# A change to a kernel

A Trainium2 kernel in Tile. Each change is traced through the code before it is run; then its result is given, and at the end why.

## The inputs

From the reference program:

~~~python
kernel_name = 'mk_perceiver_d1_seqx_r2_02f293'
~~~

The reference program's inputs, by name, type and shape:

~~~text
x: float32 [16, 64, 512]
ctx_768: float32 [16, 512, 384]
L0_xattn_Wq: float32 [512, 512]
L0_xattn_Wk: float32 [384, 512]
L0_xattn_Wv: float32 [384, 512]
L0_xattn_Wo: float32 [512, 512]
L0_xattn_bo: float32 [512]
L0_attn_Wq: float32 [512, 512]
L0_attn_Wk: float32 [512, 512]
L0_attn_Wv: float32 [512, 512]
L0_attn_Wf: float32 [16, 512]
L0_attn_Wg1: float32 [32, 512]
L0_attn_Wg2: float32 [512, 32]
L0_attn_ln_w: float32 [512]
L0_attn_Wo: float32 [512, 512]
L0_ffn_gate_w: float32 [512, 8]
L0_ffn_w1: float32 [8, 512, 2048]
L0_ffn_b1: float32 [8, 2048]
L0_ffn_w2: float32 [8, 2048, 512]
L0_ffn_b2: float32 [8, 512]
~~~

## The kernel

This version passes the check below.

~~~python
import math
from contextlib import ExitStack
import concourse.bass as bass
import concourse.tile as tile
from concourse import mybir
from concourse.masks import make_identity, make_upper_triangular
from concourse._compat import with_exitstack
F32 = mybir.dt.float32
F32R = mybir.dt.float32r
I32 = mybir.dt.int32
U32 = mybir.dt.uint32
BF16 = mybir.dt.bfloat16
AF = mybir.ActivationFunctionType
ALU = mybir.AluOpType
AX = mybir.AxisListType
PSUM = bass.MemoryType.PSUM
DRAM = bass.MemoryType.DRAM
P = 128
NB, NQ, D = 16, 64, 512
NL, DC = 512, 384
NH, HD = 8, 64
T = NB * NQ
NT = T // P
KD = D // P
KC = DC // P
KL = NL // P
EPS = 1e-5
NE, NF = 8, 2048
CAPS = [336, 304, 288, 272, 264, 256, 256, 256]
NOVER = -(-(T - min(CAPS)) // P)
SE = T + P
RING = 12
RAW = 6
S4 = 23
S3 = 8
S2 = 11
NPAD = 2
LEAD = 1
FAR = float(1 << 20)
def f32(ap):
    return ap.bitcast(F32)
@with_exitstack
def block(
    ctx: ExitStack,
    tc: tile.TileContext,
    x, ctxT, ctxN, wq, wk, wv, wo, bo,
    gq, gk, gv, wgf, wg2, lnw, go,
    gate, w1, w2, b12,
    out,
):
    nc = tc.nc
    const = ctx.enter_context(tc.tile_pool(name="const", bufs=1))
    dram = ctx.enter_context(tc.tile_pool(name="dram", bufs=1, space=DRAM))
    small = ctx.enter_context(tc.tile_pool(name="small", bufs=3))
    ident = const.tile([P, P], F32, tag="ident", name="ident")
    make_identity(nc, ident)
    mhalf = const.tile([P, 1], F32, tag="mhalf", name="mhalf")
    nc.gpsimd.memset(mhalf, -0.5)
    def lo_of(lo, src, hi, eng=None):
        (eng or nc.vector).tensor_tensor(lo, src, f32(hi), ALU.subtract)
    def mm3(ps, sh, sl, mh, ml, first, last):
        nc.tensor.matmul(ps, sh, mh, start=first, stop=False)
        nc.tensor.matmul(ps, sh, ml, start=False, stop=False)
        nc.tensor.matmul(ps, sl, mh, start=False, stop=last)
    def layernorm(dst, src, eps, key):
        st = small.tile([P, 6], F32, tag="ln_st", name=f"ln_st_{key}")
        nc.vector.bn_stats(st, src)
        mv = small.tile([P, 2], F32, tag="ln_mv", name=f"ln_mv_{key}")
        nc.vector.bn_aggr(mv, st)
        rs = small.tile([P, 1], F32, tag="ln_rs", name=f"ln_rs_{key}")
        nc.gpsimd.tensor_scalar(rs, mv[:, 1:2], eps, None, ALU.add)
        nc.gpsimd.tensor_tensor(rs, rs, mhalf, ALU.pow)
        nc.vector.tensor_scalar(dst, src, mv[:, 0:1], rs, ALU.subtract, ALU.mult)
    iotap = const.tile([P, 2], F32, tag="iotap", name="iotap")
    nc.gpsimd.iota(iotap, pattern=[[0, 2]], base=0, channel_multiplier=1, allow_small_or_imprecise_dtypes=True)
    iota8 = const.tile([P, NE], F32, tag="iota8", name="iota8")
    nc.gpsimd.iota(iota8, pattern=[[1, NE]], base=0, channel_multiplier=0, allow_small_or_imprecise_dtypes=True)
    estart = const.tile([P, NE], F32, tag="estart", name="estart")
    nc.gpsimd.tensor_scalar(estart, iota8, float(SE), None, ALU.mult)
    tri = const.tile([P, P], BF16, tag="tri", name="tri")
    make_upper_triangular(nc, tri, val=1.0, diag=False)
    ones = const.tile([P, P], BF16, tag="ones", name="ones")
    nc.gpsimd.memset(ones, 1.0)
    run = const.tile([P, NE], BF16, tag="run", name="run")
    nc.gpsimd.memset(run, 0.0)
    euler = const.tile([P, 1], F32, tag="euler", name="euler")
    nc.gpsimd.memset(euler, math.e)
    cap = const.tile([P, 64], F32, tag="cap", name="cap")
    nc.gpsimd.memset(cap, 0.0)
    for b in range(2):
        nc.gpsimd.affine_select(
            out=cap[64 * b:64 * b + 64, :], in_=cap[64 * b:64 * b + 64, :], compare_op=ALU.is_ge,
            fill=-1e30, base=0, pattern=[[1, 64]], channel_multiplier=-1)
    reset = const.tile([16, 2, 64], F32, tag="reset", name="reset")
    nc.gpsimd.memset(reset, 1.0)
    nc.gpsimd.memset(reset[:, :, 0:1], 0.0)
    lw = const.tile([P, KD], F32, tag="lw", name="lw")
    nc.sync.dma_start(lw, lnw)
    a_d = [dram.tile([4, P, KC, 512], F32, tag=f"a_d{g}", name=f"a_d{g}") for g in range(4)]
    xs_d = [dram.tile([P, 2, D], F32, tag=f"xs_d{t}", name=f"xs_d{t}") for t in range(NT)]
    x1_d = [dram.tile([P, D], F32, tag=f"x1_d{t}", name=f"x1_d{t}") for t in range(NT)]
    dc_d = [dram.tile([P, 16, 64], F32, tag=f"dc_d{t}", name=f"dc_d{t}") for t in range(NT)]
    g_d = [dram.tile([96, P], F32, tag=f"g_d{t}", name=f"g_d{t}") for t in range(NT)]
    f_d = [dram.tile([2, 16, 64], F32, tag=f"f_d{t}", name=f"f_d{t}") for t in range(NT)]
    xn_d = dram.tile([T, D], F32, tag="xn_d", name="xn_d")
    tab_d = dram.tile([NE * SE, 4], F32, tag="tab_d", name="tab_d")
    main = ctx.enter_context(ExitStack())
    ring = main.enter_context(tc.tile_pool(name="ring", bufs=RING))
    rawp = main.enter_context(tc.tile_pool(name="rawp", bufs=RAW))
    pool3 = main.enter_context(tc.tile_pool(name="pool3", bufs=S3))
    pool4 = main.enter_context(tc.tile_pool(name="pool4", bufs=S4))
    pool2 = main.enter_context(tc.tile_pool(name="pool2", bufs=S2))
    psum = main.enter_context(tc.tile_pool(name="psum", bufs=2, space=PSUM))
    def s4(shape, dt, name):
        return pool4.tile(shape, dt, tag="s4", name=name)
    def s3(shape, dt, name):
        return pool3.tile(shape, dt, tag="s3", name=name)
    def s2(shape, dt, name):
        return pool2.tile(shape, dt, tag="s2", name=name)
    def pst(shape, name):
        return psum.tile(shape, F32, tag="t", name=name, bufs=2)
    def psu(shape, name):
        return psum.tile(shape, F32, tag="u", name=name, bufs=2)
    def psw(shape, name):
        return psum.tile(shape, F32, tag="w", name=name, bufs=4)
    turn = [0]
    def split(hi, lo, raw, pool_share=0):
        nc.scalar.copy(hi, raw)
        turn[0] += 1
        on_pool = pool_share and turn[0] % pool_share == 0
        lo_of(lo, raw, hi, nc.gpsimd if on_pool else nc.vector)
    def stream(src, key, n=512, pool_share=0, scale=None, room=None):
        if room is None:
            c = ring.tile([P, 2, n], F32R, tag="ring", name=f"c_{key}")
        else:
            c = room([P, 2, n], F32R, f"c_{key}")
        r = rawp.tile([P, 512], F32, tag="raw", name=f"r_{key}")
        nc.sync.dma_start(r[:, 0:n], src)
        if scale is not None:
            nc.vector.tensor_scalar(r[:, 0:n], r[:, 0:n], scale, None, ALU.mult)
        split(c[:, 0, 0:n], c[:, 1, 0:n], r[:, 0:n], pool_share)
        return c
    gw = const.tile([P, KD, NE], F32, tag="gw", name="gw")
    GT = 256
    NG = T // GT
    def normed(g):
        xs = [s4([P, KD, GT], F32R, f"pxs_{g}_{i}") for i in range(2)]
        for u in range(GT // P):
            t = g * (GT // P) + u
            xt = s2([P, D], F32, f"pxt_{t}")
            nc.sync.dma_start(xt, x[t * P:(t + 1) * P, :])
            layernorm(xt, xt, EPS, f"a{t}")
            pt = pst([P, KD, P], f"ppt_{t}")
            for k in range(KD):
                nc.tensor.transpose(pt[:, k, :], xt[:, k * P:(k + 1) * P], ident)
            cs = slice(u * P, (u + 1) * P)
            nc.scalar.copy(xs[0][:, :, cs], pt)
            lo_of(xs[1][:, :, cs], pt, xs[0][:, :, cs])
        return xs
    def queries(g, xs):
        qd = [s4([P, 4, GT], F32R, f"qd_{g}_{i}") for i in range(2)]
        ql = [s4([64, 4, GT], F32R, f"ql_{g}_{i}") for i in range(2)]
        for j in range(4):
            pq = psu([P, GT], f"pq_{g}_{j}")
            js = slice(j * P, (j + 1) * P)
            for k in range(KD):
                mm3(pq, wqc[k][:, 0, js], wqc[k][:, 1, js], xs[0][:, k, :], xs[1][:, k, :], k == 0, k == KD - 1)
            for u in range(2):
                i, h = j // 2, 2 * (j % 2) + u
                src = pq[64 * u:64 * u + 64, :]
                nc.scalar.mul(qd[i][0:64, h, :], src, 0.125)
                nc.scalar.mul(qd[i][64:128, h, :], src, 0.125)
                nc.vector.scalar_tensor_tensor(
                    ql[i][:, h, :], src, 0.125, f32(qd[i][0:64, h, :]), ALU.mult, ALU.subtract)
        return qd, ql
    def fold(g, qd, ql, chunks=range(KC)):
        nb = GT // NQ
        for c in chunks:
            st = [s4([P, 2, NH, NQ], F32, f"ast_{g}_{c}_{i}") for i in range(2)]
            cs = slice(c * P, (c + 1) * P)
            for h in range(0, NH, 2):
                pa = psw([P, 2, nb, NQ], f"pa_{g}_{c}_{h}")
                for u in range(2):
                    pf = pa[:, u].rearrange("p b q -> p (b q)")
                    i, hh = (h + u) // 4, (h + u) % 4
                    nc.tensor.matmul(pf, stk[h + u][:, cs], qd[i][:, hh, :], start=True, stop=False)
                    nc.tensor.matmul(pf, stk[h + u][0:64, cs], ql[i][:, hh, :], start=False, stop=True)
                for i in range(2):
                    dst = st[i][:, :, h:h + 2, :].rearrange("p b h q -> p h b q")
                    src = pa[:, :, 2 * i:2 * i + 2, :]
                    if i or h == 0:
                        nc.vector.tensor_copy(dst, src)
                    else:
                        nc.scalar.copy(dst, src)
            for i in range(2):
                nc.sync.dma_start(
                    a_d[g][2 * i:2 * i + 2, :, c, :].rearrange("b p f -> p b f"),
                    st[i].rearrange("p b h q -> p b (h q)"))
    xs = [normed(0)]
    wqc = [stream(wq[:, k, :], f"wq{k}") for k in range(KD)]
    stk = []
    for h in range(NH):
        r = rawp.tile([P, 512], F32, tag="raw", name=f"rawk_{h}")
        nc.sync.dma_start(r[:, 0:DC], wk[:, h, :])
        if h % 2 == 0:
            pair = s4([P, 2, DC], F32R, f"stk_{h}")
        w = pair[:, h % 2, :]
        nc.scalar.copy(w, r[:, 0:DC])
        lo_of(w[64:128, :], r[64:128, 0:DC], w[64:128, :])
        stk.append(w)
    qq = []
    for g in range(NG):
        if g + 1 < NG:
            xs.append(normed(g + 1))
        qq.append(queries(g, xs[g]))
        if g > 0:
            fold(g - 1, *qq[g - 1])
    def load(b, part):
        if b >= NB:
            return
        if part == 0:
            ins[b] = [], [], []
        aa, tt, nn = ins[b]
        if part < KC:
            c = part
            aa.append(stream(a_d[b // 4][b % 4, :, c, :], f"a{b}_{c}"))
            tt.append(stream(ctxT[b, :, c, :], f"t{b}_{c}"))
        else:
            for l in range(KL):
                nn.append(stream(ctxN[b, :, l, :], f"n{b}_{l}", DC, 1, room=s3))
    def resident(src, n, tag):
        ws = []
        for i in range(n):
            w = s4([P, 2, 512], F32R, f"{tag}_{i}")
            r = rawp.tile([P, 512], F32, tag="raw", name=f"raw_{tag}_{i}")
            nc.sync.dma_start(r, src[:, i, :])
            split(w[:, 0, :], w[:, 1, :], r)
            ws.append(w)
        return ws
    def scores(b, hp, aa, tt):
        pss = psu([P, NL], f"s_{b}_{hp}")
        hs = slice(hp * P, (hp + 1) * P)
        for c in range(KC):
            mm3(pss, aa[c][:, 0, hs], aa[c][:, 1, hs], tt[c][:, 0, :], tt[c][:, 1, :], c == 0, c == KC - 1)
        nm = small.tile([P, 1], F32, tag="nm", name=f"nm_{b}_{hp}")
        nc.vector.tensor_reduce(nm, pss, AX.X, ALU.max, negate=True)
        p = s2([P, NL], F32, f"p_{b}_{hp}")
        sm = small.tile([P, 1], F32, tag="sm", name=f"sm_{b}_{hp}")
        nc.scalar.activation(p, pss, AF.Exp, bias=nm, accum_out=sm)
        ri = small.tile([P, 1], F32, tag="ri", name=f"ri_{b}_{hp}")
        nc.vector.reciprocal(ri, sm)
        nc.vector.tensor_scalar(p, p, ri, None, ALU.mult)
        return p
    def transp(b, hp, p, pt):
        pp = pst([P, KL, P], f"t_{b}_{hp}")
        for l in range(KL):
            nc.tensor.transpose(pp[:, l, :], p[:, l * P:(l + 1) * P], ident)
        hs = slice(hp * P, (hp + 1) * P)
        for i in range(2):
            ls = slice(2 * i, 2 * i + 2)
            nc.scalar.copy(pt[i][0][:, :, hs], pp[:, ls, :])
            lo_of(pt[i][1][:, :, hs], pp[:, ls, :], pt[i][0][:, :, hs])
    def ctx_av(b, c, nn, pt, o):
        po = psw([P, NH, NQ], f"o_{b}_{c}")
        pf = po.rearrange("p h q -> p (h q)")
        cs = slice(c * P, (c + 1) * P)
        for l in range(KL):
            mm3(pf, nn[l][:, 0, cs], nn[l][:, 1, cs], pt[l // 2][0][:, l % 2, :], pt[l // 2][1][:, l % 2, :], l == 0, l == KL - 1)
        nc.scalar.copy(o[0][:, :, b % 2, :], po)
        lo_of(o[1][:, :, b % 2, :], po, o[0][:, :, b % 2, :])
    def value_fold(t, oo):
        at = s4([P, 2, KD, P], F32R, f"at_{t}")
        for jj in range(2):
            pv = psw([P, 2, 2, P], f"v_{t}_{jj}")
            for ju in range(2):
                j = 2 * jj + ju
                js = slice(j * P, (j + 1) * P)
                o = pv[:, ju, :, :].rearrange("p a b -> p (a b)")
                for c in range(KC):
                    mh, ml = (oo[c][i][:, 2 * j:2 * j + 2, :, :].rearrange("p h b q -> p (h b q)") for i in range(2))
                    mm3(o, wvs[c][:, 0, js], wvs[c][:, 1, js], mh, ml, c == 0, c == KC - 1)
            for u in range(2):
                us = slice(64 * u, 64 * u + 64)
                js = slice(2 * jj, 2 * jj + 2)
                nc.scalar.copy(at[us, 0, js, :], pv[us, :, u, :])
                lo_of(at[us, 1, js, :], pv[us, :, u, :], at[us, 0, js, :])
        return at
    def project(t, at):
        xt = s2([P, D], F32, f"x_{t}")
        nc.sync.dma_start(xt, x[t * P:(t + 1) * P, :])
        bt = s2([P, D], F32, f"bo_{t}")
        nc.sync.dma_start(bt, bo.partition_broadcast(P))
        nc.gpsimd.tensor_tensor(xt, xt, bt, ALU.add)
        pw = psw([P, D], f"pw_{t}")
        for k in range(KD):
            mm3(pw, at[:, 0, k, :], at[:, 1, k, :], wos[k][:, 0, :], wos[k][:, 1, :], k == 0, k == KD - 1)
        nc.vector.tensor_tensor(xt, pw, xt, ALU.add)
        nc.sync.dma_start(x1_d[t], xt)
        xn = s2([P, D], F32, f"xn_{t}")
        layernorm(xn, xt, EPS, f"b{t}")
        return xn
    def spread(t, xn):
        pt = pst([P, KD, P], f"tx1_{t}")
        for k in range(KD):
            nc.tensor.transpose(pt[:, k, :], xn[:, k * P:(k + 1) * P], ident)
        xs = s4([P, 2, KD, P], F32R, f"xs_{t}")
        nc.scalar.copy(xs[:, 0], pt)
        lo_of(xs[:, 1], pt, xs[:, 0])
        nc.sync.dma_start(xs_d[t], f32(xs).rearrange("p i k q -> p i (k q)"))
        return xs
    def decays(t, xs):
        pf = psw([48, P], f"pf_{t}")
        for k in range(KD):
            mm3(pf, wgs[:, 0, k, :], wgs[:, 1, k, :], xs[:, 0, k, :], xs[:, 1, k, :], k == 0, k == KD - 1)
        g1 = small.tile([96, P], F32R, tag="g1", name=f"g1_{t}", bufs=3)
        for i in range(3):
            nc.scalar.copy(g1[32 * i:32 * i + 32, :], pf[0:32, :])
        lo_of(g1[64:96, :], pf[0:32, :], g1[64:96, :])
        nc.sync.dma_start(g_d[t], f32(g1))
        az = small.tile([16, P], F32, tag="az", name=f"az_{t}", bufs=1)
        nc.scalar.activation(az, pf[32:48, :], AF.Abs)
        nc.scalar.activation(az, az, AF.Exp, scale=-1.0)
        nc.scalar.activation(az, az, AF.Ln, bias=1.0)
        nc.vector.scalar_tensor_tensor(az, pf[32:48, :], 0.0, az, ALU.min, ALU.subtract)
        fc = small.tile([16, P], F32, tag="fc", name=f"fc_{t}", bufs=2)
        nc.vector.tensor_tensor_scan(fc, reset.rearrange("h b t -> h (b t)"), az, 0.0, ALU.mult, ALU.add)
        nc.sync.dma_start(f_d[t].rearrange("b h t -> h b t"), fc.rearrange("h (b t) -> h b t", b=2))
        fb = s4([P, 16, 64], F32, f"fb_{t}")
        for b in range(2):
            nc.sync.dma_start(fb[64 * b:64 * b + 64].rearrange("p h t -> p (h t)"),
                              f_d[t][b].rearrange("h t -> (h t)").partition_broadcast(64))
        return fc, fb
    def decay_mask(t, fc, fb):
        nc.gpsimd.tensor_tensor(fb, fb, cap.unsqueeze(1).to_broadcast([P, 16, 64]), ALU.add)
    def decay_matrix(t, fc, fb):
        pft = psw([P, 16], f"pft_{t}")
        nc.tensor.transpose(pft, fc, ident[0:16, 0:16])
        fs = small.tile([P, 16], F32, tag="fs", name=f"fs_{t}")
        nc.vector.tensor_copy(fs, pft)
        nc.vector.tensor_tensor(fb, fb, fs.unsqueeze(2).to_broadcast([P, 16, 64]), ALU.subtract)
    def decay_exp(t, fc, fb):
        nc.scalar.activation(fb, fb, AF.Exp)
        nc.sync.dma_start(dc_d[t], fb)
    ins = {}
    for i in range(4):
        load(0, i)
    wgs = const.tile([P, 2, KD, 48], F32R, tag="wgs", name="wgs")
    rg = rawp.tile([P, KD, 48], F32, tag="raw", name="raw_wg")
    nc.sync.dma_start(rg, wgf)
    split(wgs[:, 0], wgs[:, 1], rg)
    prev = oo = None
    todo = []
    def later(when, fn):
        todo.append((when, fn))
    def due(when):
        for item in [i for i in todo if i[0] <= when]:
            todo.remove(item)
            item[1]()
    def finish(t, b, oo):
        box = {}
        def put(key, fn):
            def go():
                box[key] = fn()
            return go
        later((b, 1), put("at", lambda: value_fold(t, oo)))
        later((b, 2), put("xn", lambda: project(t, box["at"])))
        w = b + 1 if t < NT - 2 else b + 1 if t < NT - 1 else NB + 3
        later((w, 0), put("xs", lambda: spread(t, box["xn"])))
        w = w if t < NT - 2 else NB + 4
        later((w, 1), put("f", lambda: decays(t, box["xs"])))
        later((w, 3), lambda: decay_mask(t, *box["f"]))
        later((w + 1, 0), lambda: decay_matrix(t, *box["f"]))
        later((w + 1, 2), lambda: decay_exp(t, *box["f"]))
    box = {}
    puts = []
    def sparse_tiles(i, *names):
        for nm in names:
            z = s4([P, 8, 2, 64], F32, f"{nm}{i}")
            nc.gpsimd.memset(z, 0.0)
            pads[nm, i] = z
    def halves(t):
        return [(b, slice(64 * b, 64 * b + 64)) for b in range(2)]
    def front(t):
        def pad(n):
            return pads[n, t % 2]
        def fetch():
            xs = s4([P, 2, KD, P], F32R, f"gxs_{t}")
            nc.gpsimd.dma_start(xs.rearrange("p i k q -> p i (k q)"), xs_d[t])
            g1 = small.tile([96, P], F32R, tag="g1", name=f"gg1_{t}", bufs=3)
            nc.gpsimd.dma_start(g1, g_d[t])
            box["xs", t] = xs
            box["g1", t] = g1
        def dense(name):
            xs = box["xs", t]
            pm = psw([P, D], f"p{name}_{t}")
            for k in range(KD):
                w = glw[name][k]
                mm3(pm, xs[:, 0, k, :], xs[:, 1, k, :], w[:, 0, :], w[:, 1, :], k == 0, k == KD - 1)
            return pm
        def keys():
            pk = dense("gk")
            ks = s2([P, D], F32, f"ks_{t}")
            nc.scalar.activation(ks, pk, AF.Silu)
            k2 = s2([P, D], F32, f"k2_{t}")
            nc.vector.tensor_tensor(k2, ks, ks, ALU.mult)
            ss = small.tile([P, 16], F32, tag="ss", name=f"ss_{t}")
            nc.vector.tensor_reduce(ss, k2.rearrange("p (h e) -> p h e", h=16), AX.X, ALU.add)
            nc.vector.tensor_scalar(ss, ss, 1e-24, None, ALU.max)
            nc.gpsimd.tensor_tensor(ss, ss, mhalf.to_broadcast([P, 16]), ALU.pow)
            kv = ks.rearrange("p (h e) -> p h e", h=16)
            nc.gpsimd.tensor_tensor(kv, kv, ss.unsqueeze(2).to_broadcast([P, 16, 32]), ALU.mult)
            box["ks", t] = ks
        def queries():
            pq = dense("gq")
            qs = s2([P, D], F32, f"qs_{t}")
            nc.scalar.activation(qs, pq, AF.Silu)
            box["qs", t] = qs
        def values():
            dst = pad("vp")
            pm = dense("gv")
            for b, bs in halves(t):
                nc.scalar.activation(dst[bs, :, b, :], pm[bs].rearrange("p (j e) -> p j e", j=8), AF.Silu)
        def gates():
            pg = psw([P, D], f"pg_{t}")
            nc.tensor.matmul(pg, box["g1", t], box["w2s"], start=True, stop=True)
            th = s2([P, 8, 2, 32], F32, f"gth_{t}")
            nc.scalar.activation(th.rearrange("p j h e -> p (j h e)"), pg, AF.Tanh, scale=0.5)
            box["th", t] = th
        return [fetch, keys, queries, values, gates]
    def middle(t):
        def pad(n):
            return pads[n, t % 2]
        def fetch():
            dc = s4([P, 16, 64], F32, f"dc_{t}")
            nc.sync.dma_start(dc, dc_d[t])
            box["dc", t] = dc
        def turn(src, n):
            pt = pst([P, 4, P], f"{n}_{t}")
            for j in range(4):
                nc.tensor.transpose(pt[:, j, :], src[:, j * P:(j + 1) * P], ident)
            return pt
        def turn_q():
            qt = pad("qt").rearrange("p (j u) h t -> p j u h t", u=2)
            pt = turn(box["qs", t], "tq")
            for u in range(2):
                for b in range(2):
                    for h in range(2):
                        rs = slice(64 * b + 32 * h, 64 * b + 32 * h + 32)
                        src = pt[64 * u + 32 * h:64 * u + 32 * h + 32, :, 64 * b:64 * b + 64]
                        if h:
                            nc.scalar.copy(qt[rs, :, u, h, :], src)
                        else:
                            nc.vector.tensor_copy(qt[rs, :, u, h, :], src)
        def turn_k():
            kt = pad("kt").rearrange("p (j u) b t -> p j u b t", u=2)
            pt = turn(box["ks", t], "tk")
            for u in range(2):
                for b, bs in halves(t):
                    src = pt[64 * u:64 * u + 64, :, 64 * b:64 * b + 64]
                    if u:
                        nc.vector.tensor_copy(kt[bs, :, u, b, :], src)
                    else:
                        nc.scalar.copy(kt[bs, :, u, b, :], src)
        def weigh(s):
            kt, dc, qt = pad("kt"), box["dc", t], pad("qt")
            pss = psu([P, 4, P], f"ps_{t}_{s}")
            for j in range(4):
                i = 4 * s + j
                nc.tensor.matmul(pss[:, j, :], kt[:, i].rearrange("p b t -> p (b t)"), qt[:, i].rearrange("p h t -> p (h t)"), start=True, stop=True)
            pa = s2([P, 4, P], F32, f"pa_{t}_{s}")
            nc.vector.tensor_tensor(pa, pss, dc[:, 8 * s:8 * s + 8, :].rearrange("p (j h) t -> p j (h t)", h=2), ALU.mult)
            box["pa", t, s] = pa
        def values(s):
            th, pa, vp = box["th", t], box["pa", t, s], pad("vp")
            if s == 0:
                box["o2", t] = s2([P, 8, 2, 32], F32, f"o2_{t}")
            o2 = box["o2", t]
            po = psu([P, 4, 2, 64], f"po_{t}_{s}")
            for j in range(4):
                i = 4 * s + j
                nc.tensor.matmul(po[:, j].rearrange("p b e -> p (b e)"), pa[:, j, :],
                                 vp[:, i].rearrange("p b e -> p (b e)"), start=True, stop=True)
            for b, bs in halves(t):
                for h in range(2):
                    nc.vector.scalar_tensor_tensor(
                        o2[bs, 4 * s:4 * s + 4, h, :], th[bs, 4 * s:4 * s + 4, h, :], 1.0,
                        po[64 * h:64 * h + 64, :, b, 32 * h:32 * h + 32], ALU.add, ALU.mult)
            if s:
                o = o2.rearrange("p j h e -> p (j h e)")
                layernorm(o, o, 4 * EPS, f"c{t}")
        return [fetch, turn_q, turn_k, lambda: (weigh(0), weigh(1)), lambda: (values(0), values(1))]
    def back(t):
        def turn_o():
            o = box["o2", t].rearrange("p j h e -> p (j h e)")
            pt = pst([P, KD, P], f"to_{t}")
            for k in range(KD):
                nc.tensor.transpose(pt[:, k, :], o[:, k * P:(k + 1) * P], ident)
            ot = s4([P, 2, KD, P], F32R, f"ot_{t}")
            nc.scalar.copy(ot[:, 0], pt)
            lo_of(ot[:, 1], pt, ot[:, 0])
            box["ot", t] = ot
            x1 = s2([P, D], F32, f"x1_{t}")
            nc.sync.dma_start(x1, x1_d[t])
            box["x1", t] = x1
        def close():
            ot, x1 = box["ot", t], box["x1", t]
            pw = psw([P, D], f"pw2_{t}")
            for k in range(KD):
                w = glw["go"][k]
                mm3(pw, ot[:, 0, k, :], ot[:, 1, k, :], w[:, 0, :], w[:, 1, :], k == 0, k == KD - 1)
            nc.vector.tensor_tensor(x1, pw, x1, ALU.add)
            nc.sync.dma_start(out[t * P:(t + 1) * P, :], x1)
            xe = s2([P, D], F32, f"xe_{t}")
            layernorm(xe, x1, EPS, f"d{t}")
            nc.sync.dma_start(xn_d[t * P:(t + 1) * P, :], xe)
            box["xe", t] = xe
        return [turn_o, close]
    def route(t):
        def turn_x():
            xe = box["xe", t]
            pt = pst([P, KD, P], f"tx_{t}")
            for k in range(KD):
                nc.tensor.transpose(pt[:, k, :], xe[:, k * P:(k + 1) * P], ident)
            xt = s2([P, KD, P], F32, f"xt_{t}")
            nc.scalar.copy(xt, pt)
            box["xt", t] = xt
        def choose():
            xt = box["xt", t]
            pl = psw([P, NE], f"pl_{t}")
            for k in range(KD):
                nc.tensor.matmul(pl, xt[:, k, :], gw[:, k, :], start=k == 0, stop=k == KD - 1)
            lg = small.tile([P, NE], F32, tag="lg", name=f"lg_{t}")
            nc.vector.tensor_copy(lg, pl)
            v8 = small.tile([P, 8], F32, tag="v8", name=f"v8_{t}")
            nc.vector.max(v8, lg)
            i8 = small.tile([P, 8], U32, tag="i8", name=f"i8_{t}")
            nc.vector.max_index(i8, v8, lg)
            ix = small.tile([P, 2], F32, tag="ix", name=f"ix_{t}")
            nc.vector.tensor_copy(ix, i8[:, 0:2])
            mk = small.tile([P, 2, NE], F32, tag="mk", name=f"mk_{t}")
            for i in range(2):
                nc.vector.tensor_scalar(mk[:, i, :], iota8, ix[:, i:i + 1], None, ALU.is_equal)
            ms = small.tile([P, NE], BF16, tag="ms", name=f"ms_{t}")
            nc.vector.tensor_tensor(ms, mk[:, 0, :], mk[:, 1, :], ALU.add)
            box["mk", t] = v8, mk, ms
        def place():
            v8, mk, ms = box["mk", t]
            pp = psw([P, NE], f"pp_{t}")
            nc.tensor.matmul(pp, tri, ms, start=True, stop=False)
            nc.tensor.matmul(pp, ones, run, start=False, stop=True)
            pb = small.tile([P, NE], F32, tag="pb", name=f"pb_{t}")
            nc.vector.tensor_tensor(pb, pp, estart, ALU.add)
            sl = small.tile([P, 2, NE], F32, tag="sl", name=f"sl_{t}")
            nc.vector.tensor_tensor(sl, mk, pb.unsqueeze(1).to_broadcast([P, 2, NE]), ALU.mult)
            sf = small.tile([P, 2], F32, tag="sf", name=f"sf_{t}")
            nc.vector.tensor_reduce(sf, sl, AX.X, ALU.add)
            si = small.tile([P, 2], I32, tag="si", name=f"si_{t}")
            nc.vector.tensor_copy(si, sf)
            nc.vector.tensor_tensor(run, run, ms, ALU.add)
            dv = small.tile([P, 1], F32, tag="dv", name=f"dv_{t}")
            nc.vector.tensor_tensor(dv, v8[:, 1:2], v8[:, 0:1], ALU.subtract)
            nc.gpsimd.tensor_tensor(dv, euler, dv, ALU.pow)
            rw = small.tile([P, 2, 4], F32, tag="rw", name=f"rw_{t}")
            nc.vector.tensor_scalar(rw[:, :, 0:2], iotap.unsqueeze(2).to_broadcast([P, 2, 2]), float(t * P), None, ALU.add)
            nc.vector.memset(rw[:, :, 3:4], 0.0)
            dn = small.tile([P, 1], F32, tag="dn", name=f"dn_{t}")
            nc.vector.tensor_scalar(dn, dv, 1.0, None, ALU.add)
            nc.vector.reciprocal(rw[:, 0, 2:3], dn)
            nc.vector.tensor_tensor(rw[:, 1, 2:3], dv, rw[:, 0, 2:3], ALU.mult)
            for i in range(2):
                put = nc.gpsimd.indirect_dma_start(
                    tab_d, bass.IndirectOffsetOnAxis(si[:, i:i + 1], 0), rw[:, i, :], None,
                    bounds_check=NE * SE - 1, oob_is_err=False)
                for other in puts:
                    tc.declare_no_dep(put.ins, other.ins, reason="no two choices share a slot")
                puts.append(put)
        return [turn_x, choose, place]
    def load_gla(n, src, scaled=False, room=None, part=None):
        for k in range(KD) if part is None else [part]:
            c = stream(src[:, k, :], f"{n}{k}", room=room, scale=lw[:, k:k + 1] if scaled else None)
            glw.setdefault(n, []).append(c)
    def load_small():
        nc.sync.dma_start(gw, gate)
        tz = s2([P, NE * SE // P, 4], F32, "tz")
        nc.gpsimd.memset(tz, 0.0)
        nc.gpsimd.memset(tz[:, :, 1:2], FAR)
        nc.sync.dma_start(tab_d.rearrange("(p r) c -> p r c", p=P), tz)
    def load_gate():
        w2r = s2([96, D], F32, "w2r")
        for i in range(3):
            nc.sync.dma_start(w2r[32 * i:32 * i + 32, :], wg2)
        w2s = s2([96, D], F32R, "w2s")
        nc.scalar.copy(w2s, w2r)
        lo_of(w2s[32:64, :], w2r[32:64, :], w2s[32:64, :])
        box["w2s"] = w2s
    glw = {}
    pads = {}
    F = {t: front(t) for t in range(NT)}
    M = {t: middle(t) for t in range(NT)}
    B = {t: back(t) for t in range(NT)}
    R = {t: route(t) for t in range(NT)}
    for c in range(KC):
        later((0, c + 1), lambda c=c: fold(NG - 1, *qq[NG - 1], chunks=[c]))
    later((16, 0), lambda: sparse_tiles(0, "kt", "qt", "vp"))
    later((15, 1), F[0][0])
    later((16, 0), lambda: load_gla("gq", gq))
    later((16, 1), lambda: load_gla("gv", gv))
    later((16, 2), F[0][2])
    later((16, 3), F[0][3])
    later((16, 3), F[0][4])
    later((16, 2), F[1][0])
    for b in range(NB + 1):
        cur = None
        if b < NB:
            aa, tt, nn = ins[b]
            pt = [[s4([P, 2, 512], F32R, f"pt_{b}_{l}_{i}") for i in range(2)] for l in range(2)]
            p = [None] * 4
            cur = (b, nn, pt, p)
        if b == 2:
            wvs = resident(wv, KC, "wvs")
            wos = resident(wo, KD, "wos")
        for hp in range(4):
            if cur is not None:
                p[hp] = scores(b, hp, aa, tt)
            if b == NB and hp == 0:
                F[0][1]()
            if hp == 0 and prev is not None:
                transp(prev[0], 3, prev[3][3], prev[2])
                if prev[0] % 2 == 0:
                    oo = [[s4([P, NH, 2, NQ], F32R, f"oo_{b}_{c}_{i}") for i in range(2)] for c in range(KC)]
            due((b, hp))
            if hp > 0 and prev is not None:
                ctx_av(prev[0], hp - 1, prev[1], prev[2], oo[hp - 1])
            if hp > 0 and cur is not None:
                transp(b, hp - 1, p[hp - 1], pt)
            load(b + 1, hp)
            if b == NB - 1:
                load_gla("gk", gk, part=hp)
                if hp == 3:
                    load_gate()
        if prev is not None and prev[0] % 2:
            finish(prev[0] // 2, b + 1, oo)
        if b == 3:
            load_small()
        prev = cur
    load_gla("go", go, True, s4)
    def do(stage, t, i):
        if 0 <= t < NT:
            stage[t][i]()
    def steps(*items):
        for item in items:
            if item is not None:
                stage, t, i = item
                if 0 <= t < NT:
                    stage[t][i]()
    last = NB
    sparse_tiles(1, "kt", "qt", "vp")
    for s in range(1, NT - 1):
        f, m, k, r = s, s - LEAD, s - LEAD - 1, s - LEAD - 2
        steps((M, m, 0), (M, m, 1), (M, m, 2), (F, f, 1))
        due((last + s, 1))
        steps((M, m, 3), (B, k, 0), (R, r - 1, 2), (F, f, 2))
        due((last + s, 2))
        steps((M, m, 4), (R, r, 0), (F, f + 1, 0), (F, f, 3), (B, k, 1), (R, r, 1), (F, f, 4))
        due((last + s, 3))
    z = NT - 1
    steps((M, z - 1, 0), (M, z - 1, 1), (M, z - 1, 2), (F, z, 1), (M, z - 1, 3), (B, z - 2, 0), (R, z - 4, 2),
          (F, z, 2), (M, z, 0), (M, z - 1, 4), (R, z - 3, 0), (F, z, 4), (M, z, 1), (M, z, 2), (F, z, 3), (R, z - 3, 1),
          (M, z, 3), (B, z - 1, 0), (R, z - 3, 2), (B, z - 2, 1), (M, z, 4), (R, z - 2, 0), (B, z - 1, 1), (R, z - 2, 1), (B, z, 0),
          (R, z - 1, 0), (R, z - 2, 2), (B, z, 1), (R, z - 1, 1), (R, z, 0), (R, z - 1, 2), (R, z, 1), (R, z, 2))
    pc = psu([P, NE], "pc")
    nc.tensor.matmul(pc, ones, run, start=True, stop=True)
    key = const.tile([P, NE], F32, tag="key", name="key")
    nc.vector.scalar_tensor_tensor(key, pc, 8.0, iota8, ALU.mult, ALU.subtract)
    order = const.tile([P, 8], F32, tag="order", name="order")
    nc.vector.max(order, key)
    perm = const.tile([P, 8], U32, tag="perm", name="perm")
    nc.vector.max_index(perm, order, key)
    def rows(r, i):
        return min(P, CAPS[r] - i * P)
    def expert(r):
        return nc.sync.value_load(perm[0:1, r:r + 1], min_val=0, max_val=NE - 1)
    def gather(r, e):
        cap_r, nblk = CAPS[r], -(-CAPS[r] // P)
        tb = small.tile([P, 3, 4], F32, tag="tb", name=f"tb_{r}", bufs=3)
        ti = small.tile([P, 3, 2], I32, tag="ti", name=f"ti_{r}", bufs=3)
        nc.sync.dma_start(tb[:, 0:nblk, :], tab_d[bass.ds(e * SE, nblk * P), :].rearrange("(i p) c -> p i c", p=P))
        nc.vector.tensor_copy(ti[:, 0:nblk, :], tb[:, 0:nblk, 0:2])
        bs = small.tile([P, 1, 20], F32, tag="bs", name=f"bs_{r}", bufs=3)
        nc.sync.dma_start(bs, b12[:, bass.ds(e, 1), :])
        xs = [s4([P, 2, cap_r], F32R, f"exs_{r}_{k}") for k in range(KD)]
        for i in range(nblk):
            n = rows(r, i)
            xg = s2([P, D], F32, f"xg_{r}_{i}")
            nc.gpsimd.indirect_dma_start(
                xg[0:n], None, xn_d, bass.IndirectOffsetOnAxis(ti[0:n, i, 0:1], 0),
                bounds_check=T - 1, oob_is_err=False)
            pt = pst([P, KD, P], f"et_{r}_{i}")
            for k in range(KD):
                nc.tensor.transpose(pt[:, k, 0:n], xg[0:n, k * P:(k + 1) * P], ident[0:n, 0:n])
            cs = slice(i * P, i * P + n)
            for k in range(KD):
                nc.scalar.copy(xs[k][:, 0, cs], pt[:, k, 0:n])
                lo_of(xs[k][:, 1, cs], pt[:, k, 0:n], xs[k][:, 0, cs])
        return tb, ti, bs, xs
    def expert_stream(w, e, fg, name, room=None):
        return [stream(w[bass.ds(e, 1), fg, :, 512 * i:512 * i + 512].rearrange("e p f -> p (e f)"), f"{name}_{i}", room=room)
                for i in range(4)]
    def up(r, fg, w, bs, xs):
        gs = [s3([P, 2, CAPS[r]], F32R, f"gs_{r}_{fg}_{f}") for f in range(4)]
        for f in range(4):
            pu = psu([P, CAPS[r]], f"pu_{r}_{fg}_{f}")
            fs = slice(f * P, (f + 1) * P)
            for k in range(KD):
                mm3(pu, w[k][:, 0, fs], w[k][:, 1, fs], xs[k][:, 0, :], xs[k][:, 1, :], k == 0, k == KD - 1)
            g = s2([P, CAPS[r]], F32, f"g_{r}_{fg}_{f}")
            nc.scalar.activation(g, pu, AF.Gelu, bias=bs[:, 0, 4 * fg + f:4 * fg + f + 1])
            nc.scalar.copy(gs[f][:, 0, :], g)
            lo_of(gs[f][:, 1, :], g, gs[f][:, 0, :])
        return gs
    def down(r, fg, w, gs, py):
        for k in range(KD):
            for f in range(4):
                mm3(py[k], w[f][:, 0, k * P:(k + 1) * P], w[f][:, 1, k * P:(k + 1) * P], gs[f][:, 0, :], gs[f][:, 1, :],
                    fg == 0 and f == 0, fg == 3 and f == 3)
    def combine(r, tb, ti, bs, py):
        yt = [s4([P, 2, CAPS[r]], F32, f"yt_{r}_{k}") for k in range(2)]
        for k in range(KD):
            nc.vector.tensor_scalar(yt[k // 2][:, k % 2], py[k], bs[:, 0, 16 + k:17 + k], None, ALU.add)
        for i in range(-(-CAPS[r] // P)):
            n = rows(r, i)
            pt = pst([P, KD, P], f"ey_{r}_{i}")
            for k in range(KD):
                nc.tensor.transpose(pt[0:n, k, :], yt[k // 2][:, k % 2, i * P:i * P + n], ident)
            y = s2([P, D], F32, f"y_{r}_{i}")
            nc.vector.tensor_scalar(y[0:n], pt[0:n].rearrange("p k q -> p (k q)"), tb[0:n, i, 2:3], None, ALU.mult)
            nc.gpsimd.indirect_dma_start(
                out, bass.IndirectOffsetOnAxis(ti[0:n, i, 1:2], 0), y[0:n], None,
                bounds_check=T - 1, oob_is_err=False, compute_op=ALU.add)
    pend = None
    e = expert(0)
    wu = expert_stream(w1, e, 0, "w1_0_0")
    nxt = e, gather(0, e)
    for r in range(NE):
        e, (tb, ti, bs, xs) = nxt
        py = [psw([P, CAPS[r]], f"py_{r}_{k}") for k in range(KD)]
        for fg in range(4):
            if r + fg > 0:
                wu = expert_stream(w1, e, fg, f"w1_{r}_{fg}")
            gs = up(r, fg, wu, bs, xs)
            if pend is not None:
                down(*pend[0])
                if pend[1] is not None:
                    combine(*pend[1])
            wd = expert_stream(w2, e, fg, f"w2_{r}_{fg}", s4)
            pend = ((r, fg, wd, gs, py), (r, tb, ti, bs, py) if fg == 3 else None)
            if fg == 0 and r + 1 < NE:
                f = expert(r + 1)
                nxt = f, gather(r + 1, f)
    down(*pend[0])
    combine(*pend[1])
    main.close()
    with ExitStack() as ph:
        sb = ph.enter_context(tc.tile_pool(name="pe_sb", bufs=1))
        ps = ph.enter_context(tc.tile_pool(name="pe_ps", bufs=1, space=PSUM))
        caps = sb.tile([P, NE], F32, tag="caps", name="caps")
        for r in range(NE):
            nc.gpsimd.memset(caps[:, r:r + 1], float(8 * CAPS[r]))
        ov = sb.tile([P, NE], F32, tag="ov", name="ov")
        nc.vector.tensor_tensor(ov, order, caps, ALU.subtract)
        need = sb.tile([P, 3, NE], F32, tag="need", name="need")
        nc.vector.tensor_scalar(need[:, 0, :], ov, 0.0, None, ALU.is_gt)
        some = sb.tile([P, 1], F32, tag="some", name="some")
        nc.vector.tensor_reduce(some, need[:, 0, :], AX.X, ALU.add)
        somei = sb.tile([P, 1], I32, tag="somei", name="somei")
        nc.vector.tensor_copy(somei, some)
        over = nc.values_load(somei[0:1, 0:1], min_val=0, max_val=NE)
        with tc.If(over > 0):
            for j in range(1, NOVER):
                nc.vector.scalar_tensor_tensor(need[:, 0, :], ov, float(8 * P * j), need[:, 0, :], ALU.is_gt, ALU.add)
            nc.vector.tensor_copy(need[:, 1, :], perm)
            nc.vector.tensor_scalar(caps, caps, 0.125, None, ALU.mult)
            nc.vector.scalar_tensor_tensor(need[:, 2, :], need[:, 1, :], float(SE), caps, ALU.mult, ALU.add)
            plan = sb.tile([P, 3, NE], I32, tag="plan", name="plan")
            nc.vector.tensor_copy(plan, need)
            with tc.For_i(0, NE, 1) as r:
                blocks = nc.values_load(plan[0:1, 0, bass.ds(r, 1)], min_val=0, max_val=NOVER)
                e = nc.values_load(plan[0:1, 1, bass.ds(r, 1)], min_val=0, max_val=NE - 1)
                row = nc.values_load(plan[0:1, 2, bass.ds(r, 1)], min_val=0, max_val=NE * SE - NOVER * P)
                with tc.For_i(0, blocks, 1) as j:
                    tb = sb.tile([P, 4], F32, tag="tb", name="otb")
                    ti = sb.tile([P, 2], I32, tag="ti", name="oti")
                    nc.sync.dma_start(tb, tab_d[bass.ds(row + j * P, P), :])
                    nc.vector.tensor_copy(ti, tb[:, 0:2])
                    xg = sb.tile([P, D], F32, tag="xg", name="oxg")
                    nc.gpsimd.indirect_dma_start(
                        xg, None, xn_d, bass.IndirectOffsetOnAxis(ti[:, 0:1], 0), bounds_check=T - 1, oob_is_err=False)
                    pt = ps.tile([P, KD, P], F32, tag="t", name="oet")
                    for k in range(KD):
                        nc.tensor.transpose(pt[:, k, :], xg[:, k * P:(k + 1) * P], ident)
                    xt = sb.tile([P, KD, P], F32, tag="oxt", name="oxt")
                    nc.vector.tensor_copy(xt, pt)
                    bs = sb.tile([P, 1, 20], F32, tag="bs", name="obs")
                    nc.sync.dma_start(bs, b12[:, bass.ds(e, 1), :])
                    py = [ps.tile([P, P], F32, tag=f"y{k}", name=f"opy_{k}") for k in range(KD)]
                    for fg in range(4):
                        r1 = sb.tile([P, 1, 2048], F32, tag="r1", name=f"or1_{fg}")
                        nc.sync.dma_start(r1, w1[bass.ds(e, 1), fg].rearrange("e p f -> p e f"))
                        r2 = sb.tile([P, 1, 2048], F32, tag="r2", name=f"or2_{fg}")
                        nc.sync.dma_start(r2, w2[bass.ds(e, 1), fg].rearrange("e p f -> p e f"))
                        g = sb.tile([P, 4, P], F32, tag="g", name=f"og_{fg}")
                        for f in range(4):
                            pu = ps.tile([P, P], F32, tag="u", name=f"opu_{fg}_{f}")
                            for k in range(KD):
                                nc.tensor.matmul(pu, r1[:, 0, 512 * k + P * f:512 * k + P * f + P], xt[:, k, :],
                                                 start=k == 0, stop=k == KD - 1)
                            nc.scalar.activation(g[:, f, :], pu, AF.Gelu, bias=bs[:, 0, 4 * fg + f:4 * fg + f + 1])
                        for k in range(KD):
                            for f in range(4):
                                nc.tensor.matmul(py[k], r2[:, 0, 512 * f + P * k:512 * f + P * k + P], g[:, f, :],
                                                 start=fg == 0 and f == 0, stop=fg == 3 and f == 3)
                    yt = sb.tile([P, KD, P], F32, tag="yt", name="oyt")
                    for k in range(KD):
                        nc.vector.tensor_scalar(yt[:, k, :], py[k], bs[:, 0, 16 + k:17 + k], None, ALU.add)
                    pt2 = ps.tile([P, KD, P], F32, tag="t", name="oey")
                    for k in range(KD):
                        nc.tensor.transpose(pt2[:, k, :], yt[:, k, :], ident)
                    y = sb.tile([P, D], F32, tag="y", name="oy")
                    nc.vector.tensor_scalar(y, pt2.rearrange("p k q -> p (k q)"), tb[:, 2:3], None, ALU.mult)
                    nc.gpsimd.indirect_dma_start(
                        out, bass.IndirectOffsetOnAxis(ti[:, 1:2], 0), y, None,
                        bounds_check=T - 1, oob_is_err=False, compute_op=ALU.add)
def layout(inputs):
    import numpy as np
    def pm(w):
        w = np.asarray(w)
        k = w.shape[0] // P
        return w.reshape(k, P, -1).transpose(1, 0, 2)
    g = {k: np.asarray(v) for k, v in inputs.items()}
    c = g["ctx_768"]
    wkT = g["L0_xattn_Wk"].T.reshape(NH, HD, DC).transpose(1, 0, 2)
    return {
        "x": g["x"].reshape(T, D),
        "ctxT": c.transpose(0, 2, 1).reshape(NB, KC, P, NL).transpose(0, 2, 1, 3),
        "ctxN": c.reshape(NB, KL, P, DC).transpose(0, 2, 1, 3),
        "wq": pm(g["L0_xattn_Wq"]),
        "wk": np.concatenate([wkT, wkT], 0),
        "wv": pm(g["L0_xattn_Wv"]),
        "wo": pm(g["L0_xattn_Wo"]),
        "bo": g["L0_xattn_bo"],
        "gq": pm(g["L0_attn_Wq"].T),
        "gk": pm(g["L0_attn_Wk"].T),
        "gv": pm(g["L0_attn_Wv"].T),
        "wgf": pm(np.concatenate([g["L0_attn_Wg1"], g["L0_attn_Wf"]], 0).T),
        "wg2": g["L0_attn_Wg2"].T,
        "lnw": g["L0_attn_ln_w"].reshape(KD, P).T,
        "go": pm(g["L0_attn_Wo"].T),
        "gate": pm(g["L0_ffn_gate_w"]),
        "w1": g["L0_ffn_w1"].reshape(NE, KD, P, 4, 512).transpose(0, 3, 2, 1, 4).reshape(NE, 4, P, 2048),
        "w2": g["L0_ffn_w2"].reshape(NE, 4, 4, P, D).transpose(0, 1, 3, 2, 4).reshape(NE, 4, P, 2048),
        "b12": np.concatenate(
            [g["L0_ffn_b1"].reshape(NE, 16, P), g["L0_ffn_b2"].reshape(NE, KD, P)], 1).transpose(2, 0, 1),
    }
def kernel(**inputs):
    import numpy as _np
    import concourse.bacc as _bacc
    from concourse.bass_utils import run_bass_kernel_spmd as _run
    nc = _bacc.Bacc("TRN2", target_bir_lowering=False, num_devices=1)
    arrays, args = {}, []
    for name, a in layout(inputs).items():
        a = _np.ascontiguousarray(a)
        arrays[f"in_{name}"] = a
        args.append(nc.dram_tensor(f"in_{name}", a.shape, mybir.dt.from_np(a.dtype), kind="ExternalInput").ap())
    out = nc.dram_tensor("out_0", (T, D), F32, kind="ExternalOutput").ap()
    with tile.TileContext(nc) as tc:
        block(tc, *args, out)
    r = _run(nc, [arrays], core_ids=[0])
    return r.results[0]["out_0"].reshape(NB, NQ, D)
~~~

## The check

Each version is built for the chip and then run in the instruction-level simulator with its race detector on. The run must end, and the outputs must be finite and agree with the reference within bounds. A version can fail by a data race, a semaphore race, a deadlock, NaN or inf, wrong values, a read of memory that it has not written, or a refusal by the build. The simulator fills memory that was never written with NaN and refuses most reads of bytes that still belong to an earlier tile. Tile gives a tile its slot at its first write; tiles of one tag take their slots in the order in which the code first writes them, while other ready work may be reordered; a deadlock over slots is found when the kernel is built.

## Change 1, to the kernel above

~~~diff
--- before.py
+++ after.py
@@ -368,9 +368,10 @@
         later((w, 0), put("xs", lambda: spread(t, box["xn"])))
         w = w if t < NT - 2 else NB + 4
         later((w, 1), put("f", lambda: decays(t, box["xs"])))
-        later((w, 3), lambda: decay_mask(t, *box["f"]))
-        later((w + 1, 0), lambda: decay_matrix(t, *box["f"]))
-        later((w + 1, 2), lambda: decay_exp(t, *box["f"]))
+        u = w + max(0, t - NT + 2)
+        later((u, 3), lambda: decay_mask(t, *box["f"]))
+        later((u + 1, 0 if t < NT - 2 else 2), lambda: decay_matrix(t, *box["f"]))
+        later((w + 1, 2) if t < NT - 2 else (w + 3, 1), lambda: decay_exp(t, *box["f"]))
     box = {}
     puts = []
     def sparse_tiles(i, *names):
~~~

### Trace

1. The diff is one hunk in `finish`.
   - `u = w + max(0, t - NT + 2)` is a new local name.
   - `decay_mask` moves to key `(u, 3)`.
   - `decay_matrix` moves to `(u + 1, 0 if t < NT - 2 else 2)`.
   - `decay_exp` moves to `(w + 1, 2)` or `(w + 3, 1)`.
   - Buffers touched through them: `fb_{t}` (tag s4), `fc_{t}` (bufs=2), `pft_{t}` (PSUM tag w), `fs_{t}`, and DRAM `dc_d[t]`. No shape changes.

2. Values for early tiles. NT = 8, NB = 16. For t = 0, `finish(0, 3, oo)` gives w = 4, `max(0, -6)` = 0, u = 4. The keys are (4,3), (5,0), (5,2), the same as before. For t = 5, b = 13, w = 14, and the keys are (14,3), (15,0), (15,2). The first six tiles are unchanged.

3. Values for the last two. For t = 6, `finish(6, 15, oo)`, the first w is 16, then `w = w if t < NT - 2 else NB + 4` makes it 20. So u = 20: mask (20,3), matrix (21,2), exp (23,1). For t = 7, w is 19 and then 20, u = 21: mask (21,3), matrix (22,2), exp (23,1). `decays` stays at (20,1) for both. Each chain keeps its order of decays, mask, matrix, exp.

4. Does holding `fb` longer exhaust the s4 slots? After the perceiver loop the long holders are four `go` weights, six pads and two `fb`, which is 12 of S4 = 23. A few `gxs`, `dc` and `ot` tiles come and go beside them, about five at once. That leaves room. `fc` has two buffers for exactly tiles 6 and 7, and no later `fc` is allocated. No slot cycle appears here.

5. Is the mask still before the matrix within one `due` call? Mask 6 at (20,3) runs at s = 4, matrix 6 at (21,2) at s = 5. Mask 7 at (21,3) runs at s = 5, matrix 7 at (22,2) at s = 6. Both are tracked through `fb`, so Tile orders GpSimd before VectorE. `pft` is a fresh psw tile, read by `nc.vector.tensor_copy(fs, pft)`. These moves hold.

6. Does any `due` call reach (23,1)? The queue only runs an item by `[i for i in todo if i[0] <= when]`. In the perceiver loop the largest key is `due((16, 3))`. After it, `for s in range(1, NT - 1)` gives s = 1 to 6, with `due((last + s, 1))`, `due((last + s, 2))`, `due((last + s, 3))` and last = 16.
   - First trip, s = 1: keys (17,1) to (17,3).
   - Middle trip, s = 4: keys (20,1) to (20,3); decays 6 and 7 and mask 6 run.
   - Last trip, s = 6: keys (22,1) to (22,3); matrix 7 runs at (22,2).
   
   The tuple (23,1) is greater than (22,3). After the loop, `z = NT - 1` and one long `steps(...)` follow, with no `due`. So `decay_exp` for tiles 6 and 7 stays in `todo` and is never traced.

7. What was lost with it? `nc.scalar.activation(fb, fb, AF.Exp)` and `nc.sync.dma_start(dc_d[t], fb)`. The second is the only writer of `dc_d[t]` in the code. With the old key (21,2), it ran at s = 5.

8. Who reads those bytes? `steps((M, z - 1, 0), ...)` runs `middle(6)`'s `fetch`: `nc.sync.dma_start(dc, dc_d[t])` with t = 6. Then `(M, z, 0)` does the same with t = 7. Each loads a [128, 16, 64] fp32 DRAM tile, 512 KiB, that no instruction has written. There is no writer, so no dependence can make the read wait for valid data, on any schedule.

9. Downstream, `weigh` multiplies `pss` by `dc` into `pa`, `values` feeds it to TensorE, and `close` puts the result into `out` rows 768 to 1023. Any NaN fill would spread there, but the load in step 8 comes first.

10. Remaining places: the late-binding lambdas capture `t` and `box` per `finish` call, and the tuple conditional parses as `later(key, fn)` with key (23,1). Neither rescues the missing call.

11. Weighing: slot and ordering concerns closed in steps 4 and 5. The certain fault is the read of `dc_d[6]` with no prior write, followed by `dc_d[7]`. A NaN in the output would be its consequence, and a build-time complaint over a tile without a writer is a less likely form. The forecast is a failure by reading never-written memory.

Verdict before the run: it reads memory that it has not written, or goes out of bounds (chance of passing: 2 in 100).

### Result

The version produced NaN or inf.

~~~text
NonfiniteError: dc_d6_126 has 131072 nan elements, 100%
~~~

## Trying a fix

Step 6 of the trace found this fault: key (23,1) lies beyond the last `due((22, 3))`, so `decay_exp` never runs for tiles 6 and 7. The message's `dc_d6` is `dc_d[6]`, unwritten as step 7 says, and its 131072 NaN elements are 128 x 16 x 64, hence 100%.

~~~diff
--- before.py
+++ after.py
@@ -372,5 +372,5 @@
         later((u, 3), lambda: decay_mask(t, *box["f"]))
         later((u + 1, 0 if t < NT - 2 else 2), lambda: decay_matrix(t, *box["f"]))
-        later((w + 1, 2) if t < NT - 2 else (w + 3, 1), lambda: decay_exp(t, *box["f"]))
+        later((w + 1, 2) if t < NT - 2 else (w + 2, 3), lambda: decay_exp(t, *box["f"]))
     box = {}
     puts = []
~~~

Key (22,3) is drained by the last `due` at s = 6, after matrix 7 at (22,2) and before `(M, z - 1, 0)` loads `dc_d[6]`, so both DRAM tiles get their writer first. The late mask and matrix keys stay. The risk is the longer hold of two `fb` tiles: with four `go` weights and six pads that is 12 of 23 slots, leaving 11 for the few `gxs`, `dc` and `ot` tiles. A pass is very likely. Chance of passing: 95 in 100.

The patched version passed the check.

The run confirms that key (22,3) emits the exponential and the store for tiles 6 and 7 and that the longer hold of both `fb` tiles still builds; it was not run on a chip. The patch cures the fault. It gives up only the key (23,1), so the exponential of tile 7 comes one key after its matrix at (22,2). The later mask and matrix keys stay, and no other place needs mending.

## Why change 1 failed

The deciding rule is the code's own: `due` runs only items with `i[0] <= when`, and an item that no call reaches emits nothing, so Tile has no write to order the fetch after. Before change 1 the exponential of the last two tiles had the key (21, 2), which the loop reached at s = 5, ahead of both fetches.

The NaN fill is the simulator's. A chip would be harmed too (not run): the decay weights of tiles 6 and 7 would be whatever `dc_d` held.

The trace in hindsight. The forecast found the right fault, though the check reported it as NaN or inf and not, as the verdict had it, as a read of unwritten memory. Step 6 decided it, and steps 7 and 8 found the sole writer and the first reader. The run reported the fill as NaN in tile 6's decay weights themselves, not in `out`.

Step 4's "about five at once" was a guess, and its list omits `xs_6`, held from (16, 0) until `decays` at (20, 1). The failing version built, but without `decay_exp` it holds each `fb` only until `decay_matrix`; the patched version holds both `fb` tiles until (22, 3) and builds. The trace named no separate second fault; the unwritten `dc_d[7]` has the same cause, and the patched version writes it.

To carry over. When a change moves deferred work to a later key in a hand-driven queue, compute that key for the last tiles and compare it with the last key ever drained. An item beyond it is silently never emitted, so look for readers of what it would have written.
